# A change to a kernel

A Trainium2 kernel in raw Bass. Each change is traced through the code before it is run; then its result is given, and at the end why.

## The inputs

From the reference program:

~~~python
kernel_name = 'mk_gnn_preln_d4_gnn_r16_704b61'
~~~

The reference program's inputs, by name, type and shape:

~~~text
x: float32 [512, 512]
src: int32 [16384]
dst: int32 [16384]
edge_type_2: int32 [16384]
edge_weight: float32 [16384]
node_vec1: float32 [512, 1]
L0_gnn_W_gcn: float32 [2, 512, 512]
L0_gnn_b_gcn: float32 [2, 512]
L0_gnn_W_mlp: float32 [2, 512, 512]
L0_gnn_b_mlp: float32 [2, 512]
L1_gnn_f_w1: float32 [64, 16]
L1_gnn_f_b1: float32 [16]
L1_gnn_f_w2: float32 [16, 16]
L1_gnn_f_b2: float32 [16]
L1_gnn_s1_w: float32 [4, 16, 512]
L1_gnn_s1_b: float32 [4, 512]
L1_gnn_b1_w: float32 [4, 16, 512]
L1_gnn_b1_b: float32 [4, 512]
L1_gnn_wq: float32 [4, 512, 512]
L1_gnn_bq: float32 [4, 512]
L1_gnn_wk: float32 [4, 512, 512]
L1_gnn_bk: float32 [4, 512]
L1_gnn_wv: float32 [4, 512, 512]
L1_gnn_bv: float32 [4, 512]
L1_gnn_wo: float32 [4, 512, 512]
L1_gnn_bo: float32 [4, 512]
L1_gnn_s2_w: float32 [4, 16, 512]
L1_gnn_s2_b: float32 [4, 512]
L1_gnn_b2_w: float32 [4, 16, 512]
L1_gnn_b2_b: float32 [4, 512]
L1_gnn_m_w1: float32 [4, 512, 512]
L1_gnn_m_b1: float32 [4, 512]
L1_gnn_m_w2: float32 [4, 512, 512]
L1_gnn_m_b2: float32 [4, 512]
L2_gnn_W: float32 [512, 512]
L2_gnn_b: float32 [512]
L2_gnn_diffusion_weights: float32 [4]
L3_gnn_basis1: float32 [30, 512, 512]
L3_gnn_att1: float32 [2, 30]
L3_gnn_gate_w1: float32 [2, 512, 1]
L3_gnn_root1: float32 [512, 512]
L3_gnn_bias1: float32 [512]
L3_gnn_basis2: float32 [30, 512, 512]
L3_gnn_att2: float32 [2, 30]
L3_gnn_gate_w2: float32 [2, 512, 1]
L3_gnn_root2: float32 [512, 512]
L3_gnn_bias2: float32 [512]
~~~

## The kernel

This version passes the check below. Parts that the changes do not touch are left out, as marked.

~~~python
from contextlib import ExitStack
import concourse.bass as bass
from concourse import mybir
ALU = mybir.AluOpType
ACT = mybir.ActivationFunctionType
AX = mybir.AxisListType
F32 = mybir.dt.float32
F32R = mybir.dt.float32r
I32 = mybir.dt.int32
I16 = mybir.dt.int16
U8 = mybir.dt.uint8
P = 128
NODES = 512
D = 512
NT = NODES // P
KT = D // P
EDGES = 16384
ET = EDGES // P
BODY = 8
SPAN = 4
TURNS = ET // BODY
SLOTS = 4
HEADS = 4
DH = D // HEADS
BLOCKS = 4
FREQS = 32
PERIOD = 16
COND = 16
BASES = 30
BSLOTS = 3
PIECES = ((0, 0), (0, 1), (1, 3))
QUADS = 4
SHIFTS = 16
PAIR = 2
UNITS = SHIFTS // PAIR
SET_ROWS = QUADS * SHIFTS
SETS0 = (D - 2 * P) // SET_ROWS
SETS1 = (D - P) // SET_ROWS
SETS = SETS0 + SETS1
EARLY_SETS = 5
STEPS = 3
RING = 7
EPS = 1e-5
SCALE = DH ** -0.5
NOEDGE = -1e30
MAGIC = 1.5 * 2 ** 23
TURN = 6.283185
class Tiles:
    def __init__(self, names, base, banks=None):
        self.at = {n: j for j, n in enumerate(names)}
        self.base, self.n, self.banks = base, len(names), banks
        self.end = base + len(names)
    def bank(self, name):
        return self.banks[name] if self.banks else self.at[name] % RING
def l1_order():
    ln = lambda s, t: [("S" + s, t), ("B" + s, t)]
    scores = lambda h: [("s", h, j) for j in range(NT)]
    PT = lambda h: [("PT", h, m) for m in range(NT)]
# ... lines 59 to 70 left out
def program(nc, x_d, src_d, dst_d, type_d, w_d, noise_d, l0, l1, l2, l3, out_d, mix_d, ct_d, x_s):
    top = ExitStack()
    with top:
        def sb(name, shape, dt=F32, ctx=top):
            return ctx.enter_context(nc.sbuf_tensor(name, shape, dt))
        def sem(name):
            return top.enter_context(nc.semaphore(name))
# ... lines 78 to 84 left out
        PER = n1.n
# ... lines 86 to 90 left out
        def highs(names, base):
            return {n: base + j for j, n in enumerate(names)}, base + len(names)
# ... lines 93 to 96 left out
        PERH = len(names1)
# ... lines 98 to 148 left out
        CT = [sb(f"CT{r}", [P, NT, NODES], I16, ctx=ec) for r in range(2)]
# ... lines 150 to 239 left out
        ring = top.enter_context(nc.psum_tensor("ring", [P, RING, 512], F32))
        mix_ps = top.enter_context(nc.psum_tensor("mix_ps", [P, D], F32))
# ... lines 242 to 261 left out
        pass_dve = sem("pass_dve")
        ct_stored = sem("ct_stored")
        ct_loaded = sem("ct_loaded")
        basis_loaded = [sem(f"basis_loaded{s}") for s in range(BSLOTS)]
        basis_used = sem("basis_used")
        mix_stored = sem("mix_stored")
        quad_loaded = [sem(f"quad_loaded{s}") for s in range(2)]
        quad_used = sem("quad_used")
        set_taken = sem("set_taken")
        set_stored = sem("set_stored")
        emb_step = sem("emb_step")
        emb_act = sem("emb_act")
        deg_step = sem("deg_step")
        deg_act = sem("deg_act")
        deg_pool = sem("deg_pool")
        cnt_step = sem("cnt_step")
        cnt_act = sem("cnt_act")
        adj_step = sem("adj_step")
        row_sums = sem("row_sums")
        weight_loaded = [sem(f"weight_loaded{s}") for s in range(2)]
        weight_hi = sem("weight_hi")
        weight_lo = sem("weight_lo")
        ln_stats = sem("ln_stats")
        ln_mv = sem("ln_mv")
        ln_var = sem("ln_var")
        ln_rstd = sem("ln_rstd")
        ln_xn = sem("ln_xn")
        h0_hi = sem("h0_hi")
        h0_ready = sem("h0_ready")
        slope_ready = sem("slope_ready")
        leaky_ready = sem("leaky_ready")
        xl_ready = sem("xl_ready")
        cond_clear = sem("cond_clear")
        cond_loaded = sem("cond_loaded")
        cond_hi = sem("cond_hi")
        cond_ready = sem("cond_ready")
        braw_loaded = sem("braw_loaded")
        brow_hi = sem("brow_hi")
        brow_ready = sem("brow_ready")
        exp_ready = sem("exp_ready")
        rden_ready = sem("rden_ready")
        probs_ready = sem("probs_ready")
        y_ready = sem("y_ready")
        l2_step = sem("l2_step")
        c_hi = sem("c_hi")
        c_ready = sem("c_ready")
        gate_exp = sem("gate_exp")
        gate_step = sem("gate_step")
        out_stored = sem("out_stored")
        block = top.enter_context(nc.Block())
        def rows(ap):
            return ap.rearrange("(t p) n -> p t n", p=P)
        W1 = 4
        W2 = W1 + 6 * BLOCKS
        W3 = W2 + 1
        slot = lambda w: (w + 2) % 3
        def last_use(w):
            if w < W1:
                return n0.base + n0.at[(("U", "H")[w % 2], w // 2, 3)]
            if w < W2:
                i, j = divmod(w - W1, 6)
                return n1.base + i * PER + n1.at[(("v", "q", "k", "o", "M", "X")[j], 3)]
            if w == W2:
                return n2.base + n2.at[("A", 0, 3)]
            l, j = divmod(w - W3, 3)
            return n3.base + n3.at[("Z", l, j, 3) if j < 2 else ("R", l, 3)]
        def block_weight(i, j):
            return l1[("wv", "wq", "wk", "wo", "m_w1", "m_w2")[j]][bass.ds(i, 1)].rearrange("a (t p) n -> p (a t) n", p=P)
        def weight_source(w):
            if w < W1:
                return rows(l0[("W_gcn", "W_mlp")[w % 2]][w // 2])
            if w < W2:
                return block_weight(*divmod(w - W1, 6))
            if w == W2:
                return rows(l2["W"])
            l, j = divmod(w - W3, 3)
            return rows(mix_d[l, j]) if j < 2 else rows(l3["root"][l])
        scales = [None, isr1[:], wloT[:], whiT[:].bitcast(F32)]
        scaled_by_act = lambda u: 4 - u % 2
        @block.sync
        def _(sp):
            for t, d in enumerate((src_d, dst_d, type_d)):
                sp.dma_start(eint[:, t, :], d.rearrange("(t p) -> t p", p=P)).then_inc(edges_loaded, 16)
            sp.dma_start(ewt[:], w_d.rearrange("(t p) -> t p", p=P)).then_inc(edges_loaded, 16)
            sp.dma_start(x[:], rows(x_d)).then_inc(x_loaded, 16)
            sp.wait_ge(const_ready, 1)
            n_small = [0]
            def small(dst, src):
                sp.dma_start(dst, src, allow_slow_non_contiguous=True).then_inc(small_loaded, 16)
                n_small[0] += 1
            for l in range(2):
                small(att[:, l, :], l3["att"][l].rearrange("(a r) b -> a (r b)", a=1).broadcast_to([P, 2 * BASES]))
                for i in range(QUADS):
                    c = SHIFTS - 1 + i * SHIFTS
                    small(att_shift[i * BASES:(i + 1) * BASES, l, c:c + SET_ROWS + 1:SET_ROWS], l3["att"][l].rearrange("r b -> b r"))
            for l in range(2):
                for r in range(2):
                    small(gw[:, l, :, r], l3["gate_w"][l][r, :, 0].rearrange("(k p) -> p k", p=P))
            vecs = [l0["b_gcn"][0:1], l0["b_mlp"][0:1], l0["b_gcn"][1:2], l0["b_mlp"][1:2]]
            vecs += [b.rearrange("(a d) -> a d", a=1) for b in (l2["b"], l3["bias"][0], l3["bias"][1])]
            for j, v in enumerate(vecs):
                small(bias_raw[2 * j:2 * j + 2, :], v.broadcast_to([2, D]))
            small(noise[:], noise_d.rearrange("n a -> a n").broadcast_to([2 * FREQS, NODES]))
            small(fw1[:], l1["f_w1"])
            small(fb1[:], l1["f_b1"].rearrange("(c a) -> c a", a=1))
            for g in range(3):
                small(fw2[:, 32 * g:32 * g + COND], l1["f_w2"])
                small(cb[32 * g:32 * g + COND, :], l1["f_b2"].rearrange("(c a) -> c a", a=1))
            small(dw[:], l2["dw"].rearrange("(a d) -> a d", a=1).broadcast_to([P, STEPS + 1]))
            assert n_small[0] == SMALL
            def load_cond(b, n, ready):
                if ready is not None:
                    sp.wait_ge(cond_ready, ready)
                for k in range(2):
                    w_, b_ = l1[("s", "b")[k] + f"{n + 1}_w"], l1[("s", "b")[k] + f"{n + 1}_b"]
                    for g in range(3):
                        sp.dma_start(craw[32 * g:32 * g + COND, k, :],
                                     w_[bass.ds(b, 1)].rearrange("a c d -> (a c) d")).then_inc(cond_loaded, 16)
                    sp.dma_start(craw[96:98, k, :], b_[bass.ds(b, 1)].broadcast_to([2, D])).then_inc(cond_loaded, 16)
            sp.wait_ge(cond_clear, 1)
            load_cond(0, 0, None)
            def first_row(t):
                if isinstance(t, int) and t < SETS0:
                    return 2 * P + t * SHIFTS, SETS0 * SHIFTS
                return (t - SETS0) * SHIFTS, SETS1 * SHIFTS
            def layer(t):
                return 0 if isinstance(t, int) and t < SETS0 else 1
            def load_unit(t, q, s):
                if not (isinstance(q, int) and isinstance(t, int) and t == q == 0):
                    sp.wait_ge(quad_used, t * UNITS + (q * 2 + (s - 1)))
                first, apart = first_row(t)
                for i in range(QUADS):
                    src = l3["basis"][layer(t)][:, bass.ds(first + (q * (2 * PAIR) + (s * PAIR + i * apart)), PAIR), :]
                    sp.dma_start(quad[i * BASES:(i + 1) * BASES, s, :, :], src).then_inc(quad_loaded[s], 16)
            def load_pair(t, q):
                for s in range(2):
                    load_unit(t, q, s)
            def store_set(t):
                sp.wait_ge(set_taken, t + 1)
                for r in range(2):
                    for i in range(QUADS):
                        part, (first, apart) = (r * QUADS + i) * SHIFTS, first_row(t)
                        sp.dma_start(mix_d[layer(t), r, bass.ds(first + i * apart, SHIFTS), :], mixed[part:part + SHIFTS, :]
                                     ).then_inc(set_stored, 16)
            def bases(c, g):
                l, k = PIECES[c]
                for s in range(BSLOTS):
                    sp.wait_ge(basis_used, g * BSLOTS + (c * BASES + (s + 1)))
                    src = l3["basis"][l][bass.ds(g * BSLOTS + s, 1), k * P:(k + 1) * P, :]
                    sp.dma_start((bas, bas, bas1)[c][:, s, :], src.rearrange("a k n -> (a k) n")).then_inc(basis_loaded[s], 16)
            def store_mix(c):
                l, k = PIECES[c]
                sp.wait_ge(basis_used, c * BASES + (BASES + BSLOTS))
                sp.dma_start(mix_d[l, :, k * P:(k + 1) * P, :].rearrange("r p n -> p r n"), (macc, macc, macc1)[c][:]
                             ).then_inc(mix_stored, 16)
            GROUPS = BASES // BSLOTS
            groups = [(c, g) for c in range(2) for g in range(GROUPS)]
            def next_groups(count):
                for c, g in groups[:count]:
                    if c and g == 0:
                        store_mix(c - 1)
                    bases(c, g)
                del groups[:count]
            pairs = [(t, q) for t in range(1, EARLY_SETS) for q in range(UNITS // 2)]
            def next_pair():
                load_pair(*pairs.pop(0))
            load_pair(0, 0)
            load_pair(0, 1)
            next_groups(1)
            load_pair(0, 2)
            load_pair(0, 3)
            next_groups(1)
            next_pair()
            store_set(0)
            next_pair()
            next_groups(1)
            next_pair()
            next_pair()
            next_groups(1)
            load_cond(0, 1, 1)
            next_pair()
            sp.wait_ge(pass_act, 2 * NT)
            sp.wait_ge(pass_dve, NT)
            for r in range(2):
                sp.dma_start(ct_d[r], CT[r][:]).then_inc(ct_stored, 16)
            store_set(1)
            for count in GROUPS_MID:
                next_groups(count)
                next_pair()
            for k, count in enumerate(GROUPS_0):
                next_groups(count)
                if k == 2:
                    store_set(2)
                next_pair()
            def load_biases(i):
                for j, name in enumerate(("bv", "bq", "bk", "bo", "m_b1", "m_b2")):
                    sp.dma_start(braw[2 * j:2 * j + 2, :], l1[name][bass.ds(i, 1)].broadcast_to([2, D])
                                 ).then_inc(braw_loaded, 16)
            def block_loads(i, nxt, last):
                t = i + EARLY_SETS
                load_cond(nxt, 0, i * 2 + 2)
                load_pair(t, 1)
                if not last:
                    sp.wait_ge(brow_ready, i + 1)
                    load_biases(nxt)
                load_pair(t, 2)
                load_cond(nxt, 1, i * 2 + 3)
                load_pair(t, 3)
                if last:
                    sp.wait_ge(tile_taken, n1.base + i * PER + n1.at[("PT", HEADS - 1, NT - 1)] + 1)
                    sp.dma_start(x[:], rows(x_s)).then_inc(x_loaded, 16)
                if not last:
                    load_pair(t + 1, 0)
                store_set(t)
            load_biases(0)
            sp.wait_ge(tile_taken, n0.end)
            sp.dma_start(rows(x_s), x[:]).then_inc(x_stored, 16)
            store_set(3)
            while pairs:
                next_groups(1)
                next_pair()
            next_groups(len(groups))
            store_mix(1)
            load_pair(EARLY_SETS, 0)
            store_set(EARLY_SETS - 1)
            with sp.Fori(0, BLOCKS - 1) as i:
                block_loads(i, i + 1, False)
            block_loads(BLOCKS - 1, BLOCKS - 1, True)
            sp.wait_ge(tile_taken, n2.base)
            for q in range(UNITS // 2):
                load_pair(SETS - 1, q)
            for r in range(2):
                sp.dma_start(Cr[r][:], ct_d[r]).then_inc(ct_loaded, 16)
            store_set(SETS - 1)
            sp.wait_ge(set_stored, 16 * 2 * QUADS * SETS)
            with sp.Fori(0, GROUPS) as k:
                bases(2, k)
            store_mix(2)
            for t in range(NT):
                sp.wait_ge(tile_taken, n3.base + n3.at[("R", 1, t)] + 1)
                sp.dma_start(out_d[t * P:(t + 1) * P, :], x[:, t, :]).then_inc(out_stored, 16)
            sp.wait_ge(out_stored, 16 * NT)
        @block.gpsimd
        def _(pool):
            g = nc.gpsimd
            for clear in (att_shift, bias_raw, fw2, cb, craw, braw, ones, half, zero_l, minus_low, minus_loww, ident, quarter):
                v = clear[:].bitcast(F32) if clear is zero_l else clear[:]
                last = g.memset(v, 1.0 if clear is ones else -0.5 if clear is half else 0.0)
            last.then_inc(const_step, 1)
            pool.wait_ge(const_step, 1)
            g.memset(cb[96:99, :], 1.0).then_inc(const_ready, 1)
            pool.wait_ge(const_ready, 1)
            g.affine_select(out=craw[:, 0, :], in_=craw[:, 0, :], compare_op=ALU.not_equal, fill=1.0, base=-98,
                            pattern=[[0, D]], channel_multiplier=1).then_inc(cond_clear, 1)
            pool.wait_ge(cond_clear, 1)
            g.memset(quarter[FREQS:2 * FREQS, :], 0.25).then_inc(const_step, 1)
            pool.wait_ge(const_step, 2)
            g.memset(minus_low[64:96, :], -1.0).then_inc(const_step, 1)
            pool.wait_ge(const_step, 3)
            g.memset(minus_loww[32:64, :], -1.0).then_inc(const_step, 1)
            pool.wait_ge(const_step, 4)
            g.affine_select(out=minus_loww[:], in_=minus_loww[:], compare_op=ALU.not_equal, fill=-1.0, base=-97,
                            pattern=[[0, 1]], channel_multiplier=1)
            g.affine_select(out=ident[:], in_=ident[:], compare_op=ALU.not_equal, fill=1.0, base=0,
                            pattern=[[-1, P]], channel_multiplier=1)
            g.iota(iota[:], [[1, NODES]], base=0, channel_multiplier=0, allow_small_or_imprecise_dtypes=True)
            g.iota(selv[:, 0, :, :], [[-2, 7], [0, P]], base=0, channel_multiplier=1, allow_small_or_imprecise_dtypes=True)
            g.iota(rowno[:], [[0, 1]], base=0, channel_multiplier=1)
            g.iota(turn_of[:, 0, :], [[-BODY, TURNS]], base=0, channel_multiplier=1, allow_small_or_imprecise_dtypes=True)
            for q in range(TURNS):
                g.memset(pow2[:, :, q], float(2 ** q))
            g.iota(freq[0:FREQS, :], [[0, 1]], base=1, channel_multiplier=1, allow_small_or_imprecise_dtypes=True
                   ).then_inc(const_step, 1)
            pool.wait_ge(const_step, 5)
            g.iota(freq[FREQS:2 * FREQS, :], [[0, 1]], base=1, channel_multiplier=1, allow_small_or_imprecise_dtypes=True
                   ).then_inc(const_ready, 1)
            def low_weight(w, s, r):
                pool.wait_ge(weight_hi, w + 1)
                g.tensor_tensor(wl[s][:], wraw[r][:], wh[s][:].bitcast(F32), ALU.subtract).then_inc(weight_lo, 1)
            def inverse_root(n, t):
                pool.wait_ge(ln_var, n + 1)
                g.tensor_tensor(rstd[:, t:t + 1], ve[:, t:t + 1], half[:, 0:1], ALU.pow).then_inc(ln_rstd, 1)
            for w in range(2):
                low_weight(w, slot(w), w % 2)
            for t in range(NT):
                inverse_root(t, t)
            pool.wait_ge(deg_step, 1)
            g.tensor_tensor(dg[:, 2, :], dg[:, 1, :], half[:], ALU.pow).then_inc(deg_pool, 1)
            for w in range(2, W1 + 2):
                low_weight(w, slot(w), w % 2)
            for j in range(NT):
                pool.wait_ge(tile_taken, cnt.base + cnt.at[("C", j)] + 1)
                g.tensor_scalar(both[:, j, :], both[:, j, :], 1.0, None, ALU.min).then_inc(adj_step, 1)
                pool.wait_ge(adj_step, 2 * j + 1)
                d = both[:, j, j * P:(j + 1) * P]
                g.tensor_tensor(d, d, ident[:], ALU.add).then_inc(adj_step, 1)
            for t in range(NT):
                inverse_root(NT + t, t)
            for t in range(NT):
                inverse_root(2 * NT + t, t)
            def block_lows(i, last):
                for j in (2, 3, 4):
                    low_weight(i * 6 + (W1 + j), j % 3, j % 2)
                for t in range(NT):
                    inverse_root(i * 8 + (12 + t), t)
                for j in (5, 6):
                    low_weight(i * 6 + (W1 + j), j % 3, j % 2)
                for t in range(NT):
                    inverse_root(i * 8 + (16 + t), t)
                if not last:
                    low_weight(i * 6 + (W1 + 7), 7 % 3, 7 % 2)
            with pool.Fori(0, BLOCKS - 1) as i:
                block_lows(i, False)
            block_lows(BLOCKS - 1, True)
            for t in range(NT):
                inverse_root(44 + t, t)
            for w in (W3, W3 + 1):
                low_weight(w, slot(w), w % 2)
            for t in range(NT):
                inverse_root(48 + t, t)
            for w in range(W3 + 2, W3 + 6):
                low_weight(w, slot(w), w % 2)
        @block.scalar
        def _(act):
            a = nc.scalar
            def high_weight(w, s, r, half_w, freed, following):
                if following is not None:
                    if not (isinstance(w, int) and w == 0):
                        act.wait_ge(weight_lo, w)
                    act.dma_start(wraw[1 - r][:], following).then_inc(weight_loaded[1 - r], 16)
                act.wait_ge(weight_loaded[r], half_w * 16 + 16)
                if freed is not None:
                    act.wait_ge(tile_ready, freed)
                a.activation(wh[s][:], wraw[r][:], ACT.Copy).then_inc(weight_hi, 1)
            def hw(w):
                late = (W3, W3 + 3)
                high_weight(w, slot(w), w % 2, w // 2, last_use(w - 3) + 1 if w >= 3 else None,
                            weight_source(w + 1) if w + 1 < W3 + 6 and w + 1 not in late else None)
            def load_mixed(w):
                l = (w - W3) // 3
                act.wait_ge(mix_stored, 16 * (2 + l))
                act.wait_ge(set_stored, 16 * 2 * QUADS * (SETS0, SETS)[l])
                act.wait_ge(weight_lo, w - 1)
                act.dma_start(wraw[w % 2][:], weight_source(w)).then_inc(weight_loaded[w % 2], 16)
            def take_set(t):
                if not (isinstance(t, int) and t == 0):
                    act.wait_ge(set_stored, t * (16 * 2 * QUADS))
                act.wait_ge(quad_used, t * UNITS + UNITS)
                a.activation(mixed[:], mix_ps[:], ACT.Copy).then_inc(set_taken, 1)
            def bank(T, name):
                return ring[:, T.bank(name), :]
            def high(T, base, name, out, func=ACT.Copy, **kw):
                act.wait_ge(tile_ready, base + (T.at[name] + 1))
                src = bank(T, name)
                if len(out.shape) == 3:
                    src = src.rearrange("p (a b) -> p a b", a=out.shape[1])
                a.activation(out, src, func, **kw).then_inc(hi_ready, 1)
            act.dma_start(wraw[0][:], weight_source(0)).then_inc(weight_loaded[0], 16)
            act.wait_ge(tile_ready, pre.base + pre.at["tab"] + 1)
            a.activation(whiT[:], ring[:, pre.bank("tab"), 3 * P:4 * P], ACT.Copy).then_inc(whi_ready, 1)
            hw(0)
            hw(1)
            act.wait_ge(flags_ready, 1)
            def turn(m, q, bits):
                with act.If(((bits >> q) & 1) > 0):
                    for u in range(BODY):
                        n = q * BODY + (m * ET + u)
                        act.wait_ge(dst_ready, n + 1)
                        s, e = u % SLOTS, bass.ds(q * BODY + u, 1)
                        for r in range(1, scaled_by_act(u)):
                            last = a.activation(ohd[:, s, r, :], ohd[:, s, 0, :].bitcast(F32), ACT.Copy,
                                                scale=scales[r][:, e])
                        last.then_inc(scaled_ready, 1)
                with act.Else():
                    act.drain().then_inc(scaled_ready, BODY)
            for m in range(NT):
                bits = act.value_load(turn_bits[0:1, m:m + 1], min_val=0, max_val=2 ** TURNS - 1)
                with act.Fori(0, TURNS // SPAN) as g:
                    with act.If(((bits >> (g * SPAN)) & (2 ** SPAN - 1)) > 0):
                        with act.Fori(0, SPAN) as q:
                            turn(m, g * SPAN + q, bits)
                    with act.Else():
                        act.drain().then_inc(scaled_ready, SPAN * BODY)
                act.wait_ge(pass_ready, m + 1)
                a.activation(CT[1][:, m, :], edge_ps[m][2], ACT.Copy).then_inc(pass_act, 1)
# ... lines 647 to 691 left out
                def hi(name, out, func=ACT.Copy):
                    high(n1, b, name, out, func)
                def hwi(j, freed):
                    if last:
                        hw(W1 + 6 * i + j)
                    else:
                        high_weight(i * 6 + (W1 + j), j % 3, j % 2, i * 3 + (W1 // 2 + j // 2), freed,
                                    block_weight(i + (j + 1) // 6, (j + 1) % 6))
                def after(name):
                    return b + (n1.at[name] + 1)
                def exps(h):
                    pr = probs_of[h % 2]
                    for j in range(NT):
                        act.wait_ge(tile_taken, after(("s", h, j)))
                        a.activation(pr[:, j, :], pr[:, j, :], ACT.Exp, bias=nmin[:, h % 2, j:j + 1], scale=-1.0,
                                     accum_out=rsum[:, h % 2, j:j + 1]).then_inc(exp_ready, 1)
                def norm_rows(s, t):
                    hi(("T" + s, t), yT_h[:, :, t * P:(t + 1) * P])
                def value(t):
                    hi(("v", t), vm_h[:, t, :])
                def query(h):
                    hi(("q", h), qk_h[:, 0, :])
                def key(h):
                    hi(("k", h), qk_h[:, 1, :])
                def query_key(h):
                    query(h)
                    key(h)
                def probs_T(h):
                    for m in range(NT):
                        hi(("PT", h, m), PT_h[:, m, :])
                def mean_value(h):
                    hi(("PV", h), oT_h[:, h, :])
                def scale_probs(h):
                    act.wait_ge(rden_ready, i * (2 * HEADS) + (2 * h + 2))
                    pr = probs_of[h % 2]
                    for j in range(NT):
                        a.activation(pr[:, j, :], pr[:, j, :], ACT.Copy, scale=rden[:, h % 2, j:j + 1]).then_inc(probs_ready, 1)
# ... lines 729 to 801 left out
        def _(dve):
            v = nc.vector
            def f(ap):
                return ap.bitcast(F32)
            def bank(T, name):
                return ring[:, T.bank(name), :]
            def ready(T, base, name):
                dve.wait_ge(tile_ready, base + (T.at[name] + 1))
            def taken(T, base, name):
                dve.wait_ge(tile_taken, base + (T.at[name] + 1))
            def low(T, base, name, hi_count, out, hi, func=None, scalar=None):
                dve.wait_ge(hi_ready, hi_count + 1)
                src = bank(T, name)
                if len(out.shape) == 3:
                    src = src.rearrange("p (a b) -> p a b", a=out.shape[1])
                if func is None:
                    v.tensor_tensor(out, src, f(hi), ALU.subtract).then_inc(tile_taken, 1)
                else:
                    v.scalar_tensor_tensor(out, src, scalar, f(hi), func, ALU.subtract).then_inc(tile_taken, 1)
            holds = [0]
            def hold():
                v.memset(pace[:, holds[0]:holds[0] + 1], 0.0)
                holds[0] += 1
            def norm_stats(src, t, n):
                v.bn_stats(stats[:, t, :], src).then_inc(ln_stats, 1)
                dve.wait_ge(ln_stats, n + 1)
                hold()
                v.bn_aggr(mv[:, t, :], stats[:, t, :]).then_inc(ln_mv, 1)
                dve.wait_ge(ln_mv, n + 1)
                v.tensor_scalar(ve[:, t:t + 1], mv[:, t, 1:2], EPS, None, ALU.add).then_inc(ln_var, 1)
            def normalise(out, src, t, n):
                dve.wait_ge(ln_rstd, n + 1)
                v.tensor_scalar(out, src, mv[:, t, 0:1], rstd[:, t:t + 1], ALU.subtract, ALU.mult).then_inc(ln_xn, 1)
# ... lines 835 to 884 left out
            def silu_argument():
                ready(pre, pre.base, "z1")
                v.tensor_scalar(sil[1][:], bank(pre, "z1")[0:COND, :], fb1[:], None, ALU.add).then_inc(tile_taken, 1)
            def silu():
                dve.wait_ge(emb_act, 2)
                v.tensor_scalar(sil[0][:], sil[0][:], 1.0, None, ALU.add).then_inc(emb_step, 1)
                dve.wait_ge(emb_step, 5)
                v.reciprocal(sil[0][:], sil[0][:]).then_inc(emb_step, 1)
                dve.wait_ge(emb_step, 6)
                v.tensor_tensor(sil[0][:], sil[0][:], sil[1][:], ALU.mult).then_inc(emb_step, 1)
            def stack_conditioning():
                xn_c = selv[:, 0, 0:NT, :].rearrange("p a b -> p (a b)")
                ready(pre, pre.base, "z2")
                v.tensor_scalar(xn_c, bank(pre, "z2"), cb[:], None, ALU.add).then_inc(tile_taken, 1)
                taken(pre, pre.base, "z2")
                v.tensor_copy(stk[:], xn_c).then_inc(emb_step, 1)
                dve.wait_ge(emb_step, 8)
                v.scalar_tensor_tensor(stk[:], f(stk[:]), minus_low[:], xn_c, ALU.mult, ALU.add).then_inc(emb_step, 1)
            def split_cond(n, count):
                dve.wait_ge(cond_loaded, count * 128 + 128)
                v.tensor_copy(cond[:, 2 * n:2 * n + 2, :], craw[:]).then_inc(cond_hi, 1)
                dve.wait_ge(cond_hi, count + 1)
                v.scalar_tensor_tensor(cond[:, 2 * n:2 * n + 2, :], f(cond[:, 2 * n:2 * n + 2, :]), minus_loww[:], craw[:],
                                       ALU.mult, ALU.add).then_inc(cond_ready, 1)
# ... lines 909 to 924 left out
            matrices = [(c, g, s) for c in range(len(PIECES)) for g in range(BASES // BSLOTS) for s in range(BSLOTS)]
            def mix(count):
                for c, g, s in matrices[:count]:
                    mix_at(c, g, s)
                del matrices[:count]
            def turn(m, q, bits):
                with dve.If(((bits >> q) & 1) > 0):
# ... lines 932 to 945 left out
            def some_turns(m, g, bits):
                with dve.If(((bits >> (g * SPAN)) & (2 ** SPAN - 1)) > 0):
                    with dve.Fori(0, SPAN) as q:
                        turn(m, g * SPAN + q, bits)
                with dve.Else():
                    dve.drain().then_inc(dst_ready, SPAN * BODY)
                    dve.drain().then_inc(onehot_ready, SPAN * BODY)
# ... lines 953 to 969 left out
            for t in range(NT):
                normalise(xn0[:, t, :], x[:, t, :], t, t)
            mix(MIX_MID[0])
            ready(mid, mid.base, "deg")
            v.tensor_copy(dg[:, 0, :], bank(mid, "deg")[:, 0:2 * NT:2]).then_inc(tile_taken, 1)
# ... lines 975 to 979 left out
            split_cond(1, 1)
            mix(MIX_MID[1])
            dve.wait_ge(deg_pool, 1)
            v.scalar_tensor_tensor(dg[:, 3, :], dg[:, 0, :], 0.0, dg[:, 2, :], ALU.is_gt, ALU.mult).then_inc(deg_step, 1)
            dve.wait_ge(deg_step, 2)
            for j in range(NT):
                v.tensor_scalar(diag[:, j, :], ident[:], dg[:, 3, j:j + 1], None, ALU.mult).then_inc(deg_step, 1)
            mix(MIX_MID[2])
            ready(mid, mid.base, "dinv")
            v.tensor_copy(D2[:], bank(mid, "dinv")).then_inc(tile_taken, 1)
# ... lines 990 to 996 left out
            for l in range(2):
                gb, ub = 1 - l, l
                for m in range(KT):
                    low(n0, n0.base, ("G", l, m), hi0[("G", l, m)], hb_l[gb][:, m, :], hb_h[gb][:, m, :])
                    mix(MIX_G[m])
                for m in range(KT):
                    low(n0, n0.base, ("U", l, m), hi0[("U", l, m)], hb_l[ub][:, m, :], hb_h[ub][:, m, :])
                    mix(MIX_G[m])
                for t in range(NT):
                    dve.wait_ge(slope_ready, 4 * l + t + 1)
# ... lines 1007 to 1011 left out
                    else:
                        v.tensor_tensor(x[:, t, :], x[:, t, :], hv[:, t % 2, :], ALU.add).then_inc(tile_taken, 1)
                    mix(MIX_H[t])
            step = [0]
            def counted(ins):
                step[0] += 1
                ins.then_inc(cnt_step, 1)
                return step[0]
            for j in range(NT):
# ... lines 1021 to 1023 left out
                C = bank(cnt, ("C", j))
# ... lines 1025 to 1029 left out
                counted(v.tensor_scalar(hasedge[:, j:j + 1], rowsum[:, 1, j:j + 1], 1.0, None, ALU.min))
                mix(MIX_CNT[j])
                dve.wait_ge(cnt_act, j + 1)
                counted(v.scalar_tensor_tensor(mask[:, j, :], ctmp[2][:], 1.0 / SCALE, ctmp[0][:], ALU.mult, ALU.add))
# ... lines 1034 to 1053 left out
                def lo(name, out, hi, **kw):
                    low(n1, b, name, hb + hi1[name], out, hi, **kw)
                def stats_of(n, name, t):
                    taken(n1, b, (name, t))
                    norm_stats(xl[:, t, :], t, n)
                def conditioned(s, t):
                    n = i * 8 + (8 + 4 * "ab".index(s) + t)
                    dve.wait_ge(ln_mv, n + 1)
                    ready(n1, b, ("S" + s, t))
                    v.scalar_tensor_tensor(yp[:, t, :], xl[:, t, :], mv[:, t, 0:1], bank(n1, ("S" + s, t)), ALU.subtract,
                                           ALU.mult).then_inc(tile_taken, 1)
                    dve.wait_ge(ln_rstd, n + 1)
                    taken(n1, b, ("S" + s, t))
                    ready(n1, b, ("B" + s, t))
                    v.scalar_tensor_tensor(yp[:, t, :], yp[:, t, :], rstd[:, t:t + 1], bank(n1, ("B" + s, t)), ALU.mult,
                                           ALU.add).then_inc(tile_taken, 1)
                def transposed(s, t):
                    c = slice(t * P, (t + 1) * P)
                    lo(("T" + s, t), yT_l[:, :, c], yT_h[:, :, c])
                def value(t):
                    lo(("v", t), vm_l[:, t, :], vm_h[:, t, :])
                def residual(name, t):
                    ready(n1, b, (name, t))
                    v.tensor_tensor(xl[:, t, :], xl[:, t, :], bank(n1, (name, t)), ALU.add).then_inc(tile_taken, 1)
                def masked(h):
                    if h == 1:
                        dve.wait_ge(x_stored, 16)
                    for j in range(NT):
                        ready(n1, b, ("s", h, j))
                        hold()
                        v.tensor_tensor_reduce(out=probs_of[h % 2][:, j, :], in0=bank(n1, ("s", h, j)), in1=mask[:, j, :],
                                               scale=-SCALE, scalar=3e38, op0=ALU.add, op1=ALU.min,
                                               accum_out=nmin[:, h % 2, j:j + 1]).then_inc(tile_taken, 1)
                def inverse_sums(h):
                    n = i * (2 * HEADS) + (2 * h + 1)
                    dve.wait_ge(exp_ready, i * 16 + (4 * h + 4))
                    v.reciprocal(rden[:, h % 2, :], rsum[:, h % 2, :]).then_inc(rden_ready, 1)
                    dve.wait_ge(rden_ready, n)
                    v.tensor_tensor(rden[:, h % 2, :], rden[:, h % 2, :], hasedge[:], ALU.mult).then_inc(rden_ready, 1)
                def query(h):
                    lo(("q", h), qk_l[:, 0, :], qk_h[:, 0, :])
                def key(h):
                    lo(("k", h), qk_l[:, 1, :], qk_h[:, 1, :])
                def probs_T(h):
                    for m in range(NT):
                        lo(("PT", h, m), PT_l[:, m, :], PT_h[:, m, :])
                def mean_value(h):
                    lo(("PV", h), oT_l[:, h, :], oT_h[:, h, :])
# ... lines 1102 to 1231 left out
        def _(pe):
            te = nc.tensor
            def begin(T, base, name):
                j = T.at[name]
                if j >= RING or not isinstance(base, int):
                    pe.wait_ge(tile_taken, base + (j - RING + 1))
                elif j == 0:
                    pe.wait_ge(tile_taken, base)
                return ring[:, T.bank(name), :]
            def taken(T, base, name):
                pe.wait_ge(tile_taken, base + (T.at[name] + 1))
            def multiply(out, pairs):
                for n, (l, r) in enumerate(pairs):
                    last = te.matmul(out, l, r, start=n == 0, stop=n == len(pairs) - 1)
                return last
            def three(lh, ll, rh, rl):
                return [(lh, rh), (lh, rl), (ll, rh)]
            def cols(ap, k, m):
                return ap[:, k, m * P:(m + 1) * P]
            def bias_to_rows(j, rows_ap):
                return (sel[:, j, :], rows_ap[:])
            def bias_to_columns(j, rows_ap, m):
                return (rows_ap[:, m * P:(m + 1) * P], sel[:, j:j + 1, :].broadcast_to([P, NT, P]))
            def transposes(out, ins):
                for n, ap in enumerate(ins):
                    last = te.transpose(out[:, n * P:(n + 1) * P], ap, ident[:])
                return last
            def mix_product(t, j):
                u = j // PAIR
                if j == 0 and not (isinstance(t, int) and t == 0):
                    pe.wait_ge(set_taken, t)
                if j % PAIR == 0:
                    pe.wait_ge(quad_loaded[u % 2], t * (UNITS // 2 * 16 * QUADS) + (u // 2 + 1) * 16 * QUADS)
                layer = 0 if isinstance(t, int) and t < SETS0 else 1
                ins = te.matmul(mix_ps[:], att_shift[0:QUADS * BASES, layer, SHIFTS - 1 - j:SHIFTS - 1 - j + P],
                                quad[0:QUADS * BASES, u % 2, j % PAIR, :], start=j == 0, stop=j == SHIFTS - 1)
                if j % PAIR == PAIR - 1:
                    ins.then_inc(quad_used, 1)
            early = [(t, j) for t in range(EARLY_SETS) for j in range(SHIFTS)]
            late = [(t, j) for t in range(EARLY_SETS + BLOCKS, SETS) for j in range(SHIFTS)]
            def mix_products(which, count):
                for t, j in which[:count]:
                    mix_product(t, j)
                del which[:count]
            pe.wait_ge(const_ready, 2)
            pe.wait_ge(edges_loaded, 64)
# ... lines 1278 to 1347 left out
            for l in range(2):
                B = n0.base
# ... lines 1350 to 1382 left out
            with pe.Fori(0, BLOCKS) as i:
                b = i * PER + n1.base
                def weight(j):
                    pe.wait_ge(weight_lo, i * 6 + (W1 + j + 1))
                    return wh[j % 3], wl[j % 3]
                def done(name):
                    taken(n1, b, name)
                def tile(name, pairs):
                    multiply(begin(n1, b, name), pairs).then_inc(tile_ready, 1)
                def condition(s, t):
                    n = "ab".index(s)
                    if t == 0:
                        pe.wait_ge(cond_ready, i * 2 + (n + 1))
                    tile(("S" + s, t), [(stk[:, t * P:(t + 1) * P], cond[:, 2 * n, :])])
                    tile(("B" + s, t), [(stk[:, t * P:(t + 1) * P], cond[:, 2 * n + 1, :])])
                def transpose_rows(s, t):
                    done(("B" + s, t))
                    out = begin(n1, b, ("T" + s, t))
                    transposes(out, [cols(yp, t, k) for k in range(KT)]).then_inc(tile_ready, 1)
                def part(out, pairs, first=False, last=False):
                    for n, (l, r) in enumerate(pairs):
                        ins = te.matmul(out, l, r, start=first and n == 0, stop=last and n == len(pairs) - 1)
                    return ins
                def rows_product(name, t, lh, ll, w, bias):
                    tile((name, t), [bias_to_rows(bias, brow)] + [p for k in range(KT) for p in
                         three(cols(lh, k, t), cols(ll, k, t), w[0][:, k, :], w[1][:, k, :])])
                def columns_product(name, m, w, rh, rl, bias):
                    tile((name, m), [bias_to_columns(bias, brow, m)] + [p for k in range(KT) for p in
                         three(cols(w[0], k, m), cols(w[1], k, m), rh[:, k, :], rl[:, k, :])])
                def value(t, w):
                    done(("Ta", t))
                    out = begin(n1, b, ("v", t))
                    part(out, [p for k in range(KT) for p in three(cols(yT_h, k, t), cols(yT_l, k, t), w[0][:, k, :], w[1][:, k, :])],
                         first=True)
                    if t == 0:
                        pe.wait_ge(brow_ready, i + 1)
                    part(out, [bias_to_rows(0, brow)], last=True).then_inc(tile_ready, 1)
                def query_key(h):
                    columns_product("q", h, wq, yT_h, yT_l, 1)
                    if h == 0:
                        weight(2)
                    columns_product("k", h, wk, yT_h, yT_l, 2)
                def scores(h):
                    done(("k", h))
                    for j in range(NT):
                        tile(("s", h, j), three(qk_h[:, 0, j * P:(j + 1) * P], qk_l[:, 0, j * P:(j + 1) * P], qk_h[:, 1, :], qk_l[:, 1, :]))
                def probs_T(h):
                    for m in range(NT):
                        if m == 0:
                            pe.wait_ge(probs_ready, i * 16 + (4 * h + 4))
                        out = begin(n1, b, ("PT", h, m))
                        transposes(out, [cols(probs_of[h % 2], j, m) for j in range(NT)]).then_inc(tile_ready, 1)
                def mean_value(h):
                    out = begin(n1, b, ("PV", h))
                    if h == 0:
                        done(("v", NT - 1))
                    for m in range(NT):
                        done(("PT", h, m))
                        last = part(out, three(cols(vm_h, m, h), cols(vm_l, m, h), PT_h[:, m, :], PT_l[:, m, :]),
                                    first=m == 0, last=m == NT - 1)
                    last.then_inc(tile_ready, 1)
                def hidden(m, half, w):
                    out = begin(n1, b, ("M", m)) if half == 0 else bank_of(("M", m))
                    c = slice(half * NODES // 2, (half + 1) * NODES // 2)
                    pairs = [(brow[:, m * P:(m + 1) * P], sel[:, 4:5, :].broadcast_to([P, NT // 2, P]))]
                    pairs += [p for k in range(KT) for p in three(cols(w[0], k, m), cols(w[1], k, m), yT_h[:, k, c], yT_l[:, k, c])]
                    ins = part(out[:, c], pairs, first=True, last=True)
                    if half:
                        ins.then_inc(tile_ready, 1)
                def bank_of(name):
                    return ring[:, n1.bank(name), :]
                block_products = list(range(SHIFTS))
                def mix_in_block(count):
                    for j in block_products[:count]:
                        mix_product(i + EARLY_SETS, j)
                    del block_products[:count]
                condition("a", 0)
                condition("a", 1)
                mix_in_block(4)
                transpose_rows("a", 0)
                condition("a", 2)
                transpose_rows("a", 1)
                w = weight(0)
                value(0, w)
                condition("a", 3)
                transpose_rows("a", 2)
                value(1, w)
                transpose_rows("a", 3)
                mix_in_block(2)
                done(("Ta", NT - 1))
                wq, wk = weight(1), (wh[2], wl[2])
                query_key(0)
                value(2, w)
                scores(0)
                query_key(1)
                for h in range(1, HEADS):
                    if h <= 2:
                        mix_in_block(2)
                    probs_T(h - 1)
                    if h == 1:
                        value(3, w)
                    scores(h)
                    mean_value(h - 1)
                    if h + 1 < HEADS:
                        query_key(h + 1)
                w = weight(3)
                head = lambda t, h: three(cols(oT_h, h, t), cols(oT_l, h, t), w[0][:, h, :], w[1][:, h, :])
                early = {}
                for t in range(2):
                    early[t] = begin(n1, b, ("o", t))
                    part(early[t], [bias_to_rows(3, brow)] + head(t, 0) + head(t, 1), first=True)
                done(("PV", HEADS - 2))
                for t in range(2):
                    part(early[t], head(t, 2))
                probs_T(HEADS - 1)
                mix_in_block(2)
                mean_value(HEADS - 1)
                mix_in_block(2)
                done(("PV", HEADS - 1))
                for t in range(2):
                    part(early[t], head(t, 3), last=True).then_inc(tile_ready, 1)
                condition("b", 0)
                condition("b", 1)
                for t in range(2, NT):
                    rows_product("o", t, oT_h, oT_l, w, 3)
                    if t == 2:
                        mix_in_block(2)
                        transpose_rows("b", 0)
                        transpose_rows("b", 1)
                    condition("b", t)
                w = weight(4)
                done(("Tb", 1))
                hidden(0, 0, w)
                hidden(1, 0, w)
                transpose_rows("b", 2)
                hidden(2, 0, w)
                transpose_rows("b", 3)
                hidden(3, 0, w)
                done(("Tb", NT - 1))
                for m in range(KT):
                    hidden(m, 1, w)
                w = weight(5)
                for t in range(NT):
                    out = begin(n1, b, ("X", t))
                    part(out, [bias_to_rows(5, brow)], first=True)
                    for k in range(KT):
                        if t == 0:
                            done(("M", k))
                        last = part(out, three(cols(vm_h, k, t), cols(vm_l, k, t), w[0][:, k, :], w[1][:, k, :]), last=k == KT - 1)
                    last.then_inc(tile_ready, 1)
            B = n2.base
            mix_products(late, 4)
            for t in range(NT):
                pe.wait_ge(y_ready, t + 1)
                transposes(begin(n2, B, ("T", t)), [cols(y2, t, k) for k in range(KT)]).then_inc(tile_ready, 1)
            mix_products(late, 4)
            pe.wait_ge(weight_lo, W2 + 1)
            s = slot(W2)
            for t in range(NT):
                taken(n2, B, ("T", t))
                multiply(begin(n2, B, ("A", 0, t)), [bias_to_rows(4, bias_rows)] + [p for k in range(KT) for p in
                         three(cols(y2T_h, k, t), cols(y2T_l, k, t), wh[s][:, k, :], wl[s][:, k, :])]).then_inc(tile_ready, 1)
            pe.wait_ge(l2_step, STEPS + NT + 1)
            for k in range(1, STEPS + 1):
                c = (k - 1) % 2
                mix_products(late, 4)
                taken(n2, B, ("A", k - 1, NT - 1))
                for t in range(NT):
                    multiply(begin(n2, B, ("A", k, t)), [p for m in range(NT) for p in
                             ((cols(adj_r, m, t), cur_h[:, c, m, :]), (cols(adj_r, m, t), cur_l[:, c, m, :]))]).then_inc(tile_ready, 1)
            B = n3.base
            assert not late
            for t in range(NT):
                pe.wait_ge(y_ready, NT + t + 1)
                transposes(begin(n3, B, ("T", t)), [cols(y3, t, k) for k in range(KT)]).then_inc(tile_ready, 1)
            for l in range(2):
                h, hl = hT_h[l], hT_l[l]
                taken(n3, B, ("T", NT - 1) if l == 0 else ("R", 0, KT - 1))
                out = begin(n3, B, ("g", l))
                for t in range(NT):
                    last = multiply(out[:, 2 * t:2 * t + 2], [p for k in range(KT) for p in
                                    three(cols(h, k, t), cols(hl, k, t), gwh[:, l, k, :], gwl[:, l, k, :])])
                last.then_inc(tile_ready, 1)
                for r in range(2):
                    w = W3 + 3 * l + r
                    pe.wait_ge(weight_lo, w + 1)
                    for t in range(NT):
                        multiply(begin(n3, B, ("Z", l, r, t)), [p for k in range(KT) for p in
                                 three(cols(h, k, t), cols(hl, k, t), wh[slot(w)][:, k, :], wl[slot(w)][:, k, :])]).then_inc(tile_ready, 1)
                w = W3 + 3 * l + 2
                pe.wait_ge(weight_lo, w + 1)
                wrh, wrl = wh[slot(w)], wl[slot(w)]
                pe.wait_ge(c_ready, 2)
                taken(n3, B, ("Z", l, 1, NT - 1))
                for m in range(NT):
                    if l == 0:
                        pairs = [bias_to_columns(5, bias_rows, m)]
                        pairs += [p for k in range(KT) for p in three(cols(wrh, k, m), cols(wrl, k, m), h[:, k, :], hl[:, k, :])]
                        pairs += [p for r in range(2) for t in range(NT) for p in
                                  three(Z_h[:, r, t, m * P:(m + 1) * P], Z_l[:, r, t, m * P:(m + 1) * P], C_h[:, r, t, :], C_l[:, r, t, :])]
                    else:
                        pairs = [bias_to_rows(6, bias_rows)]
                        pairs += [p for k in range(KT) for p in three(cols(h, k, m), cols(hl, k, m), wrh[:, k, :], wrl[:, k, :])]
                        pairs += [p for r in range(2) for t in range(NT) for p in
                                  three(C_h[:, r, t, m * P:(m + 1) * P], C_l[:, r, t, m * P:(m + 1) * P], Z_h[:, r, t, :], Z_l[:, r, t, :])]
                    multiply(begin(n3, B, ("R", l, m)), pairs).then_inc(tile_ready, 1)
SMALL = 2 + 2 * QUADS + 4 + 7 + 1 + 2 + 6 + 1
CNT = 5
MIX_MID = (3, 3, 0)
MIX_G = (2, 2, 1, 2)
MIX_H = (1, 1, 0, 2)
MIX_CNT = (1, 1, 1, 1)
MIX_3 = (6, 2, 2)
GROUPS_MID = (1, 1)
_mixed = [BSLOTS * NT + sum(MIX_MID) + l * (2 * sum(MIX_G) + sum(MIX_H)) + n for l in range(2)
          for n in (sum(MIX_G), 2 * sum(MIX_G), 2 * sum(MIX_G) + sum(MIX_H))]
_loaded = [NT + sum(GROUPS_MID)] + [min(n // BSLOTS + 1, 2 * BASES // BSLOTS) for n in _mixed]
GROUPS_0 = [b - a for a, b in zip(_loaded, _loaded[1:])]
_L0 = ["W_gcn", "b_gcn", "W_mlp", "b_mlp"]
_L1 = ["f_w1", "f_b1", "f_w2", "f_b2", "s1_w", "s1_b", "b1_w", "b1_b", "wq", "bq", "wk", "bk", "wv", "bv", "wo", "bo",
       "s2_w", "s2_b", "b2_w", "b2_b", "m_w1", "m_b1", "m_w2", "m_b2"]
_L2 = ["W", "b", "diffusion_weights"]
_L3 = [f"{n}{l}" for l in (1, 2) for n in ("basis", "att", "gate_w", "root", "bias")]
_INS = (["x", "src", "dst", "edge_type_2", "edge_weight", "node_vec1"] + [f"L0_gnn_{n}" for n in _L0]
        + [f"L1_gnn_{n}" for n in _L1] + [f"L2_gnn_{n}" for n in _L2] + [f"L3_gnn_{n}" for n in _L3])
def kernel(**inputs):
    import numpy as _np
    import concourse.bacc as _bacc
    from concourse import mybir as _mybir
    from concourse.bass_utils import run_bass_kernel_spmd as _run
    nc = _bacc.Bacc("TRN2", target_bir_lowering=False, num_devices=1)
    arrays, d = {}, {}
    for name in _INS:
        a = _np.ascontiguousarray(inputs[name])
        arrays[f"in_{name}"] = a
        d[name] = nc.dram_tensor(f"in_{name}", a.shape, _mybir.dt.from_np(a.dtype), kind="ExternalInput").ap()
    out = nc.dram_tensor("out", (NODES, D), _mybir.dt.float32, kind="ExternalOutput").ap()
    mix_d = nc.dram_tensor("mix_scratch", (2, 2, D, D), _mybir.dt.float32).ap()
    ct_d = nc.dram_tensor("count_scratch", (2, P, NT, NODES), _mybir.dt.int16).ap()
    x_s = nc.dram_tensor("row_scratch", (NODES, D), _mybir.dt.float32).ap()
    l0 = {n: d[f"L0_gnn_{n}"] for n in _L0}
    l1 = {n: d[f"L1_gnn_{n}"] for n in _L1}
    l2 = {"W": d["L2_gnn_W"], "b": d["L2_gnn_b"], "dw": d["L2_gnn_diffusion_weights"]}
    l3 = {n: [d[f"L3_gnn_{n}{l}"] for l in (1, 2)] for n in ("basis", "att", "gate_w", "root", "bias")}
    program(nc, d["x"], d["src"], d["dst"], d["edge_type_2"], d["edge_weight"], d["node_vec1"], l0, l1, l2, l3, out, mix_d, ct_d, x_s)
    r = _run(nc, [arrays], core_ids=[0])
    return r.results[0]["out"]
~~~

## The check

Each version is built for the chip and then run in the instruction-level simulator with its race detector on. The run must end, and the outputs must be finite and agree with the reference within bounds. A version can fail by a data race, a semaphore race, a deadlock, NaN or inf, wrong values, a read of memory that it has not written, or a refusal by the build. The simulator fills memory that was never written with NaN and refuses most reads of bytes that still belong to an earlier tile.

## Change 1, to the kernel above

~~~diff
--- before.py
+++ after.py
@@ -449,10 +449,10 @@
                 next_groups(count)
                 next_pair()
             for k, count in enumerate(GROUPS_0):
-                next_groups(count)
                 if k == 2:
                     store_set(2)
                 next_pair()
+                next_groups(count)
             def load_biases(i):
                 for j, name in enumerate(("bv", "bq", "bk", "bo", "m_b1", "m_b2")):
                     sp.dma_start(braw[2 * j:2 * j + 2, :], l1[name][bass.ds(i, 1)].broadcast_to([2, D])
@@ -1588,10 +1588,10 @@
                     multiply(begin(n3, B, ("R", l, m)), pairs).then_inc(tile_ready, 1)
 SMALL = 2 + 2 * QUADS + 4 + 7 + 1 + 2 + 6 + 1
 CNT = 5
-MIX_MID = (3, 3, 0)
-MIX_G = (2, 2, 1, 2)
-MIX_H = (1, 1, 0, 2)
-MIX_CNT = (1, 1, 1, 1)
+MIX_MID = (3, 1, 0)
+MIX_G = (2, 2, 2, 2)
+MIX_H = (2, 1, 1, 2)
+MIX_CNT = (0, 0, 0, 0)
 MIX_3 = (6, 2, 2)
 GROUPS_MID = (1, 1)
 _mixed = [BSLOTS * NT + sum(MIX_MID) + l * (2 * sum(MIX_G) + sum(MIX_H)) + n for l in range(2)
~~~

### Trace

1. Hunks.
   - Sync queue: inside `for k, count in enumerate(GROUPS_0)`, `next_groups(count)` moves behind `store_set(2)` and `next_pair()`. Among what it touches are `bas`, `macc`, `quad`, `mixed`, `basis_loaded`, `quad_loaded`, `basis_used`, `quad_used`, `mix_stored`, `set_taken`, `set_stored`.
   - Constants: `MIX_MID` sum 6 to 4, `MIX_G` 7 to 8, `MIX_H` 4 to 6, `MIX_CNT` 4 to 0. These set how many matrices the vector queue mixes at each place and, through `_mixed`, `GROUPS_0`.

2. Derived counts.
   - Before: `_mixed` = 25, 32, 36, 43, 50, 54; `_loaded` = 6, 9, 11, 13, 15, 17, 19; `GROUPS_0` = 3, 2, 2, 2, 2, 2.
   - After: 12+4 = 16 precede layer 0, and each layer adds 8+8+6 = 22. `_mixed` = 24, 32, 38, 46, 54, 60; `_loaded` = 6, 9, 11, 13, 16, 19, 20, the last capped by `min`; `GROUPS_0` = 3, 2, 2, 3, 3, 1.
   - The `groups` list holds 20, so the later `next_groups(1)` calls slice an empty list harmlessly.

3. Do the loads cover each segment? 9 groups are 27 matrices against 24; 11 are 33 against 32; 13 are 39 against 38; 16 are 48 against 46; 19 are 57 against 54; 20 are 60 against 60. Every segment is covered.

4. Can a group load wait for a mix that comes after it? `bases` waits for `g * BSLOTS + (c * BASES + (s + 1))`, and `store_mix` needs 33 for 30 matrices, so three counts come ahead of the mixes. Group 8, s=2 needs 27, so 24 mixes: exactly the end of G in layer 0. Group 15, s=2 needs 45 of 46; group 18 needs 54 of 54. None demands a mix beyond its segment.

5. Piece change: group 10 is (1,0), reached at k=1. `store_mix(0)` waits for 33, met after 30 mixes from groups 0..9, within U of layer 0, whose end is 32. How `mix_at` orders its reuse of `macc` is left out; the store still precedes `bases(1, 0)`, as before.

6. The totals: the visible mixes before the blocks were 12+6+36+4 = 58; they are now 60. `store_mix(1)` needs 63, thus 60 mixes, so two more came from an unprinted call. If that call took two literally, it would now reach piece 2, whose load comes only after `tile_taken` reaches `n2.base`: a hang. If it takes whatever remains of 60, it takes none. The printed lines do not decide this.

7. The moved order: which pair comes first? Thirteen pairs of loads precede or begin here: set 0's four, then (1,0)..(1,3), (2,0), (2,1), (2,2); k=0 takes (2,3). `load_unit(2, 3, 1)` waits for `quad_used` 16+(6+0) = 22, so all of pair (2,2) must be consumed before group 6 arrives.

8. Does the vector queue block the tensor queue first? At G it holds 16 mixes with 18 loaded. `MIX_G[0]` = 2 reaches 18; m=1 needs matrix 18, in group 6. The vector queue therefore halts after the low of ("G", 0, 1). The tensor queue may still issue later G tiles, since `begin` looks back `RING` = 7 tiles. It stops only where a product needs G taken. Pair (2,2) is loaded after group 5, whose last wait is 18, met at 15 mixes, inside the mid phase. If its four products are issued in mid or among the G tiles, group 6 follows and the cycle opens. If they come only after a wait on G, it closes. The lines placing them are left out.

9. Middle trip, k=2: `store_set(2)` needs `set_taken` 3, hence `quad_used` 24, pair (2,3); pair (3,1) then needs (3,0) consumed. The vector queue enters H with 33 loaded and 32 mixed, and stalls in the first `mix(2)`. One pair per segment keeps both earlier conditions within reach. Last trip, k=5: matrix 57 is needed at H t=2, behind pair (4,0), which needs (3,3) consumed.

10. Buffers: every `quad` and `bas` reload keeps its own wait and a slot semaphore, so the reorder opens no overwrite. Mixing order over matrices is unchanged, and so are the sums.

11. Forecast: the riskiest access is the delayed load of group 6, with slack from the seven-bank ring and the lowered `MIX_MID`. No printed line closes a cycle, and the counts meet 60 exactly. The leaning is a pass, with a deadlock as the main alternative.

Verdict before the run: it passes the check (chance of passing: 64 in 100).

### Result

The version passed the check.

## Why change 1 passed

A near version deadlocked:

~~~text
DeadlockException: Deadlock detected!
simulate(): machine quiescent with 28 timeline(s) still parked — deadlock:
  core 0 I-1107: parked on SemWait { wait: SyncWait { sync_type: semaphore, id: 108, ant_name: Some("tile_taken"), wait_mode: sem_ge_imm, wait_value: Some(32), wait_reg: None }, receive_overhead_ns: 35 }
  core 0 I-2025: parked on SemWait { wait: SyncWait { sync_type: semaphore, id: 137, ant_name: Some("cnt_step"), wait_mode: sem_ge_imm, wait_value: Some(7), wait_reg: None }, receive_overhead_ns: 8 }
[cut]
~~~

From that version to this one:

~~~diff
--- before.py
+++ after.py
@@ -1589,8 +1589,8 @@
 SMALL = 2 + 2 * QUADS + 4 + 7 + 1 + 2 + 6 + 1
 CNT = 5
-MIX_MID = (3, 3, 0)
-MIX_G = (3, 2, 1, 2)
-MIX_H = (2, 1, 0, 2)
-MIX_CNT = (1, 0, 0, 0)
+MIX_MID = (3, 1, 0)
+MIX_G = (2, 2, 2, 2)
+MIX_H = (2, 1, 1, 2)
+MIX_CNT = (0, 0, 0, 0)
 MIX_3 = (6, 2, 2)
 GROUPS_MID = (1, 1)
~~~

The easiest break is the count of vector-side mixes before the blocks. Twelve come first, then `MIX_MID` adds 4, and each of two layers adds twice 8 plus 6: 12+4+44 = 60, exactly pieces 0 and 1 (`2 * BASES`). `MIX_CNT = (0, 0, 0, 0)` adds none. Matrix index 60 opens piece 2, and `bases(2, k)` is issued only after `sp.wait_ge(tile_taken, n2.base)`, so that mix cannot run in the cnt phase.

The near version reaches 12+6+2*(2*8+5) = 60 before cnt, and `MIX_CNT[0] = 1` asks for a 61st. `mix(MIX_CNT[j])` stands before the mask step, so the vector queue stops there and never reaches `n2.base`.

The message fits: one instruction parks on `cnt_step` 7. With `CNT = 5` that is likely the scalar engine at j=1, though the message names no engine. The waiter at `tile_taken` 32 is not identified.

The rule comes from the code: a load waiting on later progress of its own consumer deadlocks. The moved load order stands in both versions, and this run completes with it.

On a chip. No chip run of this version is shown, and a pass in the simulator leaves that open.

The trace in hindsight. Steps 2, 3 and 6 decided it: every segment is covered, and the total is 60. Step 6 names the boundary into piece 2 but leaves it to an unprinted call; the result shows that call does not overrun. Step 7 is false in "Thirteen pairs of loads": set 0's four plus seven `next_pair` calls make 11, with k=0 taking (2,3) as the twelfth. Its wait of 22 is right. The cycle feared in step 8 rested on left-out tensor lines; the result settles that it does not close. Step 5's reuse of `macc` also rested on left-out lines, and this run shows no race there.

To carry over. When redistributing counts of work whose loads are issued in stages, add the counts up to each stage boundary and check that none asks for an item whose load waits on later progress of the same consumer.
